# Moving the RMS scaling of the attention values from the ScalarE PSUM copy to the GpSimd pass that places them in the value matrix

A Trainium2 kernel in raw Bass, reviewed for correctness before it was run.

## The reference

~~~python
import numpy as np
import jax
import jax.numpy as jnp
def _softmax(x, axis=-1):
    return jax.nn.softmax(x, axis=axis)
def _gelu(x):
    return jax.nn.gelu(x, approximate=True)
def _silu(x):
    return jax.nn.silu(x)
def _sigmoid(x):
    return jax.nn.sigmoid(x)
def _layernorm(x, axis=-1, eps=1e-05):
    m = jnp.mean(x, axis=axis, keepdims=True)
    v = jnp.var(x, axis=axis, keepdims=True)
    return (x - m) / jnp.sqrt(v + eps)
def _scatter_add(tgt, idx, src, axis=0):
    return tgt.at[idx].add(src)
def _segment_sum(src, seg, n):
    return jax.ops.segment_sum(src, seg, n)
kernel_name = 'mk_seq_postln_d1_jaxref_r8_f08679'
def setup_inputs(seed: int=0):
    np.random.seed(seed)
    _w = jnp.asarray
    def _L0_attn_setup():
        import jax, jax.numpy as jnp
        import numpy as np
        N_EMBD = 128
        N_HEAD = 16
        HEAD_DIM = N_EMBD // N_HEAD
        KV_RANK = 32
        Q_RANK = 64
        ROPE_DIM = 32
        B, T = (2, 256)
        EPS = 1e-06
        def _rope_tables(T, dim):
            inv_freq = 1.0 / 10000.0 ** (np.arange(0, dim, 2, dtype=np.float32) / dim)
            t = np.arange(T, dtype=np.float32)
            freqs = np.outer(t, inv_freq)
            emb = np.concatenate([freqs, freqs], -1)
            return (jnp.asarray(np.cos(emb)), jnp.asarray(np.sin(emb)))
        def _apply_rope(x, cos, sin):
            d2 = x.shape[-1] // 2
            x1, x2 = (x[..., :d2], x[..., d2:])
            rot = jnp.concatenate([-x2, x1], axis=-1)
            return x * cos[None, None, :, :] + rot * sin[None, None, :, :]
        key = jax.random.key(seed)
        ks = jax.random.split(key, 10)
        def w(k, fan_in, fan_out):
            return jax.random.normal(k, (fan_in, fan_out), dtype=jnp.float32) * fan_in ** (-0.5)
        return {'x': jax.random.normal(ks[0], (B, T, N_EMBD), dtype=jnp.float32), 'W_kv': w(ks[1], N_EMBD, KV_RANK), 'g_kv': jnp.ones((KV_RANK,), dtype=jnp.float32), 'W_kdec': w(ks[2], KV_RANK, N_HEAD * HEAD_DIM), 'W_vdec': w(ks[3], KV_RANK, N_HEAD * HEAD_DIM), 'W_q': w(ks[4], N_EMBD, Q_RANK), 'W_qdec': w(ks[5], Q_RANK, N_HEAD * HEAD_DIM), 'W_krope': w(ks[6], N_EMBD, N_HEAD * ROPE_DIM), 'W_qrope': w(ks[7], Q_RANK, N_HEAD * ROPE_DIM), 'W_o': w(ks[8], N_HEAD * HEAD_DIM, N_EMBD)}
    _L0_attn_in = _L0_attn_setup()
    def _L0_ffn_setup():
        import jax, jax.numpy as jnp
        import numpy as np
        E = 16
        G = 4
        EPG = E // G
        K = 4
        TOPK_GROUP = 2
        PER_GROUP_K = K // TOPK_GROUP
        def _route(xf, router_w, correction_bias):
            S = xf.shape[0]
            logits = xf @ router_w.T
            scores = jax.nn.sigmoid(logits)
            sb = scores + correction_bias
            grp_top = jax.lax.top_k(sb.reshape(S, G, EPG), PER_GROUP_K)[0]
            group_scores = grp_top.sum(axis=-1)
            _, group_idx = jax.lax.top_k(group_scores, TOPK_GROUP)
            group_mask = jnp.zeros((S, G), sb.dtype).at[jnp.arange(S)[:, None], group_idx].set(1.0)
            score_mask = jnp.broadcast_to(group_mask[:, :, None], (S, G, EPG)).reshape(S, E)
            masked = jnp.where(score_mask > 0, sb, -jnp.inf)
            _, topk_idx = jax.lax.top_k(masked, K)
            w = jnp.take_along_axis(scores, topk_idx, axis=1)
            w = w / (w.sum(axis=-1, keepdims=True) + 1e-20)
            return (topk_idx, w, scores)
        key = jax.random.key(seed)
        ks = jax.random.split(key, 9)
        B, T, C, H, HS = (2, 128, 128, 32, 256)
        std = 0.02
        return {'x': jax.random.normal(ks[0], (B, T, C), jnp.float32), 'router_w': jax.random.normal(ks[1], (E, C), jnp.float32) * std, 'correction_bias': jnp.zeros((E,), jnp.float32), 'gate_w': jax.random.normal(ks[2], (E, C, H), jnp.float32) * std, 'up_w': jax.random.normal(ks[3], (E, C, H), jnp.float32) * std, 'down_w': jax.random.normal(ks[4], (E, H, C), jnp.float32) * std, 'shared_gate_w': jax.random.normal(ks[5], (HS, C), jnp.float32) * std, 'shared_up_w': jax.random.normal(ks[6], (HS, C), jnp.float32) * std, 'shared_down_w': jax.random.normal(ks[7], (C, HS), jnp.float32) * std}
    _L0_ffn_in = _L0_ffn_setup()
    _d = {'L0_attn_x': _L0_attn_in['x'], 'L0_attn_W_kv': _L0_attn_in['W_kv'], 'L0_attn_g_kv': _L0_attn_in['g_kv'], 'L0_attn_W_kdec': _L0_attn_in['W_kdec'], 'L0_attn_W_vdec': _L0_attn_in['W_vdec'], 'L0_attn_W_q': _L0_attn_in['W_q'], 'L0_attn_W_qdec': _L0_attn_in['W_qdec'], 'L0_attn_W_krope': _L0_attn_in['W_krope'], 'L0_attn_W_qrope': _L0_attn_in['W_qrope'], 'L0_attn_W_o': _L0_attn_in['W_o'], 'L0_ffn_router_w': _L0_ffn_in['router_w'], 'L0_ffn_correction_bias': _L0_ffn_in['correction_bias'], 'L0_ffn_gate_w': _L0_ffn_in['gate_w'], 'L0_ffn_up_w': _L0_ffn_in['up_w'], 'L0_ffn_down_w': _L0_ffn_in['down_w'], 'L0_ffn_shared_gate_w': _L0_ffn_in['shared_gate_w'], 'L0_ffn_shared_up_w': _L0_ffn_in['shared_up_w'], 'L0_ffn_shared_down_w': _L0_ffn_in['shared_down_w']}
    _x0 = _d['L0_attn_x']
    _d['L0_attn_x'] = jax.random.normal(jax.random.fold_in(jax.random.key(seed), 1), (16, 512, 128), dtype=_x0.dtype)
    del _x0
    return _d
def reference(L0_attn_x, L0_attn_W_kv, L0_attn_g_kv, L0_attn_W_kdec, L0_attn_W_vdec, L0_attn_W_q, L0_attn_W_qdec, L0_attn_W_krope, L0_attn_W_qrope, L0_attn_W_o, L0_ffn_router_w, L0_ffn_correction_bias, L0_ffn_gate_w, L0_ffn_up_w, L0_ffn_down_w, L0_ffn_shared_gate_w, L0_ffn_shared_up_w, L0_ffn_shared_down_w):
    def _L0_attn_ref(x, W_kv, g_kv, W_kdec, W_vdec, W_q, W_qdec, W_krope, W_qrope, W_o):
        import jax, jax.numpy as jnp
        import numpy as np
        N_EMBD = 128
        N_HEAD = 16
        HEAD_DIM = N_EMBD // N_HEAD
        KV_RANK = 32
        Q_RANK = 64
        ROPE_DIM = 32
        B, T = (2, 256)
        EPS = 1e-06
        def _rope_tables(T, dim):
            inv_freq = 1.0 / 10000.0 ** (np.arange(0, dim, 2, dtype=np.float32) / dim)
            t = np.arange(T, dtype=np.float32)
            freqs = np.outer(t, inv_freq)
            emb = np.concatenate([freqs, freqs], -1)
            return (jnp.asarray(np.cos(emb)), jnp.asarray(np.sin(emb)))
        def _apply_rope(x, cos, sin):
            d2 = x.shape[-1] // 2
            x1, x2 = (x[..., :d2], x[..., d2:])
            rot = jnp.concatenate([-x2, x1], axis=-1)
            return x * cos[None, None, :, :] + rot * sin[None, None, :, :]
        Bx, Tx, C = x.shape
        kv_c = x @ W_kv
        kv_c = kv_c * jax.lax.rsqrt(jnp.mean(kv_c * kv_c, axis=-1, keepdims=True) + EPS) * g_kv
        q_c = x @ W_q
        def heads(y, d):
            return y.reshape(Bx, Tx, N_HEAD, d).transpose(0, 2, 1, 3)
        k_content = heads(kv_c @ W_kdec, HEAD_DIM)
        v = heads(kv_c @ W_vdec, HEAD_DIM)
        q_content = heads(q_c @ W_qdec, HEAD_DIM)
        k_rope = heads(x @ W_krope, ROPE_DIM)
        q_rope = heads(q_c @ W_qrope, ROPE_DIM)
        cos, sin = _rope_tables(Tx, ROPE_DIM)
        q_rope = _apply_rope(q_rope, cos, sin)
        k_rope = _apply_rope(k_rope, cos, sin)
        q = jnp.concatenate([q_content, q_rope], axis=-1)
        k = jnp.concatenate([k_content, k_rope], axis=-1)
        scale = 1.0 / jnp.sqrt(jnp.float32(q.shape[-1]))
        scores = jnp.einsum('bhqd,bhkd->bhqk', q, k) * scale
        causal = jnp.tril(jnp.ones((Tx, Tx), dtype=bool))
        scores = jnp.where(causal[None, None], scores, jnp.float32(-jnp.inf))
        attn = jax.nn.softmax(scores, axis=-1)
        out = jnp.einsum('bhqk,bhkd->bhqd', attn, v)
        out = out.transpose(0, 2, 1, 3).reshape(Bx, Tx, N_HEAD * HEAD_DIM)
        return out @ W_o
    def _L0_ffn_ref(x, router_w, correction_bias, gate_w, up_w, down_w, shared_gate_w, shared_up_w, shared_down_w):
        import jax, jax.numpy as jnp
        import numpy as np
        E = 16
        G = 4
        EPG = E // G
        K = 4
        TOPK_GROUP = 2
        PER_GROUP_K = K // TOPK_GROUP
        def _route(xf, router_w, correction_bias):
            S = xf.shape[0]
            logits = xf @ router_w.T
            scores = jax.nn.sigmoid(logits)
            sb = scores + correction_bias
            grp_top = jax.lax.top_k(sb.reshape(S, G, EPG), PER_GROUP_K)[0]
            group_scores = grp_top.sum(axis=-1)
            _, group_idx = jax.lax.top_k(group_scores, TOPK_GROUP)
            group_mask = jnp.zeros((S, G), sb.dtype).at[jnp.arange(S)[:, None], group_idx].set(1.0)
            score_mask = jnp.broadcast_to(group_mask[:, :, None], (S, G, EPG)).reshape(S, E)
            masked = jnp.where(score_mask > 0, sb, -jnp.inf)
            _, topk_idx = jax.lax.top_k(masked, K)
            w = jnp.take_along_axis(scores, topk_idx, axis=1)
            w = w / (w.sum(axis=-1, keepdims=True) + 1e-20)
            return (topk_idx, w, scores)
        B, T, C = x.shape
        S = B * T
        xf = x.reshape(S, C)
        sg = xf @ shared_gate_w.T
        su = xf @ shared_up_w.T
        shared_out = jax.nn.silu(sg) * su @ shared_down_w.T
        topk_idx, w, _scores = _route(xf, router_w, correction_bias)
        combine = jnp.zeros((S, E), xf.dtype).at[jnp.arange(S)[:, None], topk_idx].add(w)
        g = jnp.einsum('sc,ech->esh', xf, gate_w)
        u = jnp.einsum('sc,ech->esh', xf, up_w)
        h = jax.nn.silu(g) * u
        hw = h * combine.T[:, :, None]
        routed = jnp.einsum('esh,ehc->sc', hw, down_w)
        return (shared_out + routed).reshape(B, T, C)
    x = L0_attn_x
    x = _layernorm(x + _L0_attn_ref(x, L0_attn_W_kv, L0_attn_g_kv, L0_attn_W_kdec, L0_attn_W_vdec, L0_attn_W_q, L0_attn_W_qdec, L0_attn_W_krope, L0_attn_W_qrope, L0_attn_W_o), axis=-1)
    x = _layernorm(x + _L0_ffn_ref(x, L0_ffn_router_w, L0_ffn_correction_bias, L0_ffn_gate_w, L0_ffn_up_w, L0_ffn_down_w, L0_ffn_shared_gate_w, L0_ffn_shared_up_w, L0_ffn_shared_down_w), axis=-1)
    return x
_drawn_inputs = setup_inputs
def setup_inputs(seed=0):
    import zlib
    import numpy as np
    out = dict(_drawn_inputs(seed))
    spreads = {'L0_attn_g_kv': (1.0, 0.2), 'L0_ffn_correction_bias': (0.0, 0.8)}
    factors = {'L0_ffn_router_w': 8.0,
     'L0_ffn_gate_w': 8.0,
     'L0_ffn_up_w': 8.0,
     'L0_ffn_down_w': 8.0,
     'L0_ffn_shared_gate_w': 6.955,
     'L0_ffn_shared_up_w': 6.856,
     'L0_ffn_shared_down_w': 6.902}
    for name, (base, spread) in spreads.items():
        noise = np.random.default_rng([zlib.crc32(name.encode()), seed]).standard_normal(out[name].shape)
        drawn = base * np.exp(spread * noise) if base else spread * noise
        out[name] = jnp.asarray(drawn.astype(out[name].dtype))
    for name, factor in factors.items():
        out[name] = (out[name] * factor).astype(out[name].dtype)
    return out
~~~

## The kernel before

This version passed the check below.

Parts that the change does not touch are left out, as marked.

~~~python
import concourse.bass as bass
from concourse import mybir
from contextlib import ExitStack
B, T, C = 16, 512, 128
NH, HD, RD = 16, 8, 32
FD = HD + RD
QR, KR = 64, 32
E, NG, HE = 16, 4, 32
EG = E // NG
TOPG, TOPK = 2, 4
HS = 256
P = 128
NT = T // P
RMS_EPS, LN_EPS = 1e-6, 1e-5
BH = P // FD
FR = BH * FD
SLOTS = (2 * NH + BH - 1) // BH * BH
FB = SLOTS // BH
HG = 4
GROUPS = NH // HG
PAIRS = NH // 2
SCALE = 1.0 / float(FD) ** 0.5
HIDDEN = -1e30
SLOT = 32
VW = HD + 1
PS = 5
MAX_STEPS = (((0, 3, 0),), ((0, 2, 0), (0, 0, 384)), ((1, 3, 0),), ((1, 2, 0), (1, 0, 384)),
             ((0, 1, 0), (1, 1, 256)))
EXP_STEPS = (((0, 0, 0),), ((0, 1, 0), (0, 3, 384)), ((1, 0, 0),), ((1, 1, 0), (1, 3, 384)),
             ((0, 2, 0), (1, 2, 256)))
SB = PS * PAIRS
HALVES = 2
CHUNKS = 6
AHEAD = 13
# ... lines 35 to 71 left out
STEADY = steady_steps()
ITEMS = {phase: [item for item in STEADY if item[1] in batches] for phase, batches in
         (("before", (1,)), ("first", (0, 1)), ("steady", (-1, 0, 1)), ("last", (-1, 0)), ("after", (-1,)))}
SCRATCH = ("turn_x", "latents", "k_rope", "q_rope", "contents", "features", "turn_heads",
           "project_out", "turn_x1", "logits")
SCRATCH_BANKS = (2, 3)
# ... lines 78 to 84 left out
def slots_of(n, i, half):
    heads = [h for h in range(NH * half // HALVES, NH * (half + 1) // HALVES) if (n * NH + h) % BH == i]
    return heads[0], heads[-1] + 1, (n * NH + heads[0]) // BH, (n * NH + heads[-1]) // BH + 1
STACKED = 16 * CHUNKS * BH
def after(engine, semaphore, value):
    if not isinstance(value, int) or value > 0:
        engine.wait_ge(semaphore, value)
def mla_moe_kernel(nc, x, w_qkv, w_kvdec, g_kv, w_qdec, w_krope, w_qrope, w_o, router, bias,
                   gate, up, down, sgate, sup, sdown, cos, sin, out, x1_dram, x1t_dram, cw_dram):
    f32, f32r, bf16 = mybir.dt.float32, mybir.dt.float32r, mybir.dt.bfloat16
    ALU, ACT, AX = mybir.AluOpType, mybir.ActivationFunctionType, mybir.AxisListType
    ctx = ExitStack()
    def sb(name, shape, dt=f32):
        return ctx.enter_context(nc.sbuf_tensor(name, shape, dt))
    def sem(name):
        return ctx.enter_context(nc.semaphore(name))
    with ctx:
# ... lines 102 to 105 left out
        wqd = sb("wqd", [QR, P])
        wkr = sb("wkr", [P, RD * NH])
        wqr = sb("wqr", [QR, RD * NH])
        wo = sb("wo", [P, C])
        rw = sb("rw", [P, E])
# ... lines 111 to 124 left out
        ms = sb("ms", [P, NT])
        rr = sb("rr", [P, NT])
        feat = sb("feat", [P, 2, SLOTS, FD])
        turned = [sb("tk", [P, NH, RD]), sb("tq", [P, NH, RD])]
        hi = sb("hi", [P, FB, T], f32r)
        lo = sb("lo", [P, FB, T], f32r)
        ks = sb("ks", [P, NH, T], f32r)
        qs = sb("qs", [P, NH, T], f32r)
        vn = sb("vn", [P, NT, NH, HD])
        va = sb("va", [P, NT, NH * VW + SLOT - VW])
        probs = sb("probs", [P, 2, 2 * PS, T])
        nm = sb("nm", [P, 2, NT, HG])
        rows = sb("rows", [HG, 1, 2, T], f32r)
        ot = sb("ot", [P, T])
        rs = sb("rs", [P, NT, HG])
        on = sb("on", [P, NT, NH, HD])
        st6 = sb("st6", [P, NT, 6])
        mv = sb("mv", [P, NT, 2])
# ... lines 143 to 159 left out
        psum = ctx.enter_context(nc.psum_tensor("psum", [P, 8, T], f32))
# ... lines 161 to 163 left out
        CONSTS = 9
# ... lines 165 to 170 left out
        s_rr = sem("inverse_rms_ready")
        s_vn = sem("next_values_copied")
        s_va = sem("values_in_place")
        s_rope = sem("rotary_added")
        s_hi = sem("high_parts_ready")
# ... lines 176 to 198 left out
        FE = E * HE
        FH = FE + HS
        HB = FH // P
        arena = probs[:, :, :, :].rearrange("p a s t -> p (a s t)")
        taken = [0]
        def view(size):
            taken[0] += size
            return arena[:, taken[0] - size:taken[0]]
        wge, wue, wsh, wdn = view(FE), view(FE), view(2 * HS), view(FH)
        xd = [view(NT * C).rearrange("p (n d) -> p n d", n=NT) for _ in range(2)]
        xdt = [view(T) for _ in range(2)]
        cwd = [view(NT * E).rearrange("p (n e) -> p n e", n=NT) for _ in range(2)]
        act_out = [view(FH) for _ in range(2)]
        hid = [view(FH) for _ in range(2)]
        hidt = [view(FH).rearrange("p (k t) -> p k t", k=HB) for _ in range(2)]
        zd = [view(NT * C).rearrange("p (n d) -> p n d", n=NT) for _ in range(2)]
        yd = [v[:, :, :] for v in (xn, x1)]
        s_we = sem("expert_matrices_loaded")
        s_dx = [sem(f"chunk_loaded{q}") for q in range(2)]
        s_g = sem("gates_made")
        s_u = sem("hidden_made")
        s_act = sem("gates_activated")
        s_hid = sem("hidden_multiplied")
        s_hw = sem("hidden_weighted")
        s_ht = sem("hidden_transposed")
        s_hta = sem("hidden_copied_by_scalar")
        s_htv = sem("hidden_copied_by_vector")
        s_yd = sem("down_projected")
        s_zd = sem("residual_added")
        s_vd = sem("chunk_variance_ready")
        s_rd = sem("chunk_rstd_ready")
        s_od = sem("chunk_normalised")
        s_out = [sem(f"chunk_stored{q}") for q in range(2)]
        s_dvd = sem("dve_chain_of_experts")
        block = ctx.enter_context(nc.Block())
        @block.sync
        def _(sp):
            for dst, src in ((wqkv[:, :], w_qkv), (wkvd[QR:QR + KR, 0:2 * P], w_kvdec), (gkv[QR:QR + KR, :], g_kv),
                             (wqd[:, :], w_qdec), (wkr[:, :], w_krope), (wqr[:, :], w_qrope),
                             (wo[:, :], w_o), (rw[:, :], router),
                             (bias_sb[:, :], bias.partition_broadcast(P)),
                             (cos_sb[:, :, :], cos.rearrange("(n p) d -> p n d", p=P)),
                             (sin_sb[:, :, :], sin.rearrange("(n p) d -> p n d", p=P))):
                sp.dma_start(dst, src).then_inc(s_w, 16)
            def attend(b, phase):
                use = scratch_uses(b, phase)
                for item in ITEMS[phase]:
                    kind, d, u, k = item
                    c = b + d
                    if kind == "load_x":
                        after(sp, s_qct, c)
                        sp.dma_start(xn[:, :, :], x[c].rearrange("(n p) d -> p n d", p=P)).then_inc(s_x, 16)
                    elif kind == "load_residual":
                        after(sp, s_x1, NT * c)
                        sp.dma_start(xr[:, :, :], x[c].rearrange("(n p) d -> p n d", p=P)).then_inc(s_xr, 16)
                    elif kind == "stack":
                        if k == 0:
                            if u == 0:
                                n, made = use[("features", 1, NT - 1, 2)]
                                after(sp, s_read[n], made)
                            after(sp, s_exp, SB * c - (SB // 2 if u == 0 else 0))
                        n, part = k // 3, k % 3
                        stack, source = ((ks, (hi, lo, hi)), (qs, (hi, hi, lo)))[n]
                        for i in range(BH):
                            h0, h1, f0, f1 = slots_of(n, i, u)
                            sp.dma_start(stack[part * FD:part * FD + FD, h0:h1:BH, :].bitcast(f32),
                                         source[part][i * FD:i * FD + FD, f0:f1, :].bitcast(f32)).then_inc(s_stk[u], 16)
                    elif kind == "rows":
                        after(sp, s_mh, GROUPS * c + u + 1)
                        after(sp, s_ml, GROUPS * c + u + 1)
                        for n in range(2):
                            sp.dma_start(qs[3 * FD + n:3 * FD + n + 1, HG * u:HG * u + HG, :].bitcast(f32),
                                         rows[:, 0, n, :].bitcast(f32)).then_inc(s_row[u], 16)
                    elif kind == "turn_x1":
                        after(sp, s_x1, NT * c + NT)
                        sp.dma_start(x1_dram[c].rearrange("(n p) d -> p n d", p=P), x1[:, :, :]).then_inc(s_kept, 16)
                    elif kind == "logits":
                        n, made = use[("turn_x1", -1, 0, 0)]
                        after(sp, s_read[n], made)
                        sp.dma_start(x1t_dram[c], x1t[:, :]).then_inc(s_keptt, 16)
                    elif kind == "route" and u == 6:
                        after(sp, s_cw, c + 1)
                        sp.dma_start(cw_dram[c], cw[:, :, :].rearrange("p n e -> p (n e)")).then_inc(s_keptw, 16)
            attend(-1, "before")
            attend(0, "first")
            with sp.Fori(1, B - 1) as b:
                attend(b, "steady")
            attend(B - 1, "last")
            attend(B, "after")
            sp.wait_ge(s_kept, 16 * B)
            sp.wait_ge(s_keptt, 16 * B)
            sp.wait_ge(s_keptw, 16 * B)
            sp.wait_ge(s_pv, GROUPS * B)
            for dst, src in ((wge, gate), (wue, up), (wsh[:, 0:HS], sgate), (wsh[:, HS:], sup),
                             (wdn[:, 0:FE].rearrange("p (k c) -> p k c", c=C), down.rearrange("(k p) c -> p k c", p=P)),
                             (wdn[:, FE:].rearrange("p (k c) -> p k c", c=C), sdown.rearrange("(k p) c -> p k c", p=P))):
                sp.dma_start(dst, src).then_inc(s_we, 16)
            with sp.Fori(0, B // 2) as i:
                for q in range(2):
                    b = 2 * i + q
                    sp.wait_ge(s_u, NT * 2 * i)
                    sp.wait_ge(s_zd, NT * 2 * i)
                    sp.dma_start(xd[q], x1_dram[b].rearrange("(n p) d -> p n d", p=P)).then_inc(s_dx[q], 16)
                    sp.dma_start(xdt[q], x1t_dram[b]).then_inc(s_dx[q], 16)
                    sp.dma_start(cwd[q].rearrange("p n e -> p (n e)"), cw_dram[b]).then_inc(s_dx[q], 16)
                for q in range(2):
                    b = 2 * i + q
                    sp.wait_ge(s_od, NT * b + NT)
                    sp.dma_start(out[b].rearrange("(n p) d -> p n d", p=P), yd[q]).then_inc(s_out[q], 16)
            for q in range(2):
                sp.wait_ge(s_out[q], 16 * (B // 2))
        @block.gpsimd
        def _(pool):
            pool.memset(ident[:, :], 0.0).then_inc(s_zero, 1)
            pool.memset(identb[:, :], 0.0).then_inc(s_zero, 1)
            pool.memset(maskb[:, :], 0.0).then_inc(s_zero, 1)
            pool.memset(lower[:, :, :], 0.0).then_inc(s_zero, 1)
            pool.memset(feat[:, :, 2 * NH:, :], 0.0).then_inc(s_zero, 1)
            pool.memset(ones[:, :], 1.0).then_inc(s_const, 1)
            pool.memset(mhalf[:, :], -0.5).then_inc(s_const, 1)
            pool.wait_ge(s_zero, 5)
            for m in (ident, identb):
                pool.affine_select(out=m[:, :], in_=m[:, :], compare_op=ALU.not_equal, fill=1.0, base=0,
                                   pattern=[[-1, P]], channel_multiplier=1).then_inc(s_const, 1)
            pool.affine_select(out=maskb[:, :], in_=maskb[:, :], compare_op=ALU.is_ge, fill=HIDDEN, base=0,
                               pattern=[[-1, P]], channel_multiplier=1).then_inc(s_const, 1)
            pool.affine_select(out=lower[:, :, :], in_=lower[:, :, :], compare_op=ALU.is_ge, fill=1.0, base=0,
                               pattern=[[-1, E], [1, E]], channel_multiplier=0).then_inc(s_const, 1)
            def attend(b, phase):
                use = scratch_uses(b, phase)
                for item in ITEMS[phase]:
                    kind, d, u, k = item
                    c = b + d
                    if kind == "contents":
                        after(pool, s_ms, NT * c + u + 1)
                        pool.tensor_tensor(out=rr[:, u:u + 1], in0=ms[:, u:u + 1], in1=mhalf[:, 0:1],
                                           op=ALU.pow).then_inc(s_rr, 1)
                    elif kind in ("k_rope", "q_rope"):
                        n = kind == "q_rope"
                        bank, made = use[item]
                        after(pool, s_read[bank], made)
                        rope = feat[:, u % 2, NH * n:NH * n + NH, HD:]
                        pool.tensor_tensor(out=rope, in0=rope, in1=turned[n][:, :, :], op=ALU.add).then_inc(s_rope, 1)
                    elif kind == "values":
                        after(pool, s_pv, GROUPS * c)
                        after(pool, s_vn, NT * c + NT)
                        pool.tensor_copy(va[:, :, 0:NH * VW].rearrange("p n (h d) -> p n h d", h=NH)[:, :, :, 0:HD],
                                         vn[:, :, :, :]).then_inc(s_va, 1)
                    elif kind == "exp" and k == PS - 1:
                        after(pool, s_msk, 3 * (PAIRS * c + u))
                        after(pool, s_exp, PS * (PAIRS * c + u) + PS)
                        pool.tensor_tensor(out=tick[:, 1:2], in0=mhalf[:, 0:1], in1=mhalf[:, 0:1], op=ALU.add)
                        at = probs[:, (u // 2) % 2, :, :]
                        s = PS * (u % 2)
                        for part in (at[:, s:s + 4, 0:P], at[:, s + 1:s + 4:2, 3 * P:4 * P],
                                     at[:, s + 4, :].rearrange("p (a c) -> p a c", a=2)[:, :, 0:P]):
                            pool.affine_select(out=part, in_=part, compare_op=ALU.is_ge, fill=0.0, base=0,
                                               pattern=[[0, part.shape[1]], [1, P]],
                                               channel_multiplier=-1).then_inc(s_msk, 1)
                    elif kind == "x1":
                        after(pool, s_var, c + 1)
                        pool.tensor_tensor(out=rstd[:, :], in0=ve[:, :], in1=mhalf[:, :], op=ALU.pow).then_inc(s_rstd, 1)
            attend(-1, "before")
            attend(0, "first")
            with pool.Fori(1, B - 1) as b:
                attend(b, "steady")
            attend(B - 1, "last")
            attend(B, "after")
            with pool.Fori(0, B // 2) as i:
                for q in range(2):
                    pool.wait_ge(s_dx[q], 48 * i + 48)
                    for t in range(NT):
                        n = NT * (2 * i + q) + t
                        pool.wait_ge(s_hid, 2 * n + 2)
                        h = hid[t % 2][:, 0:FE].rearrange("p (e k) -> p e k", e=E)
                        pool.tensor_tensor(out=h, in0=h, in1=cwd[q][:, t, :].unsqueeze(2).to_broadcast([P, E, HE]),
                                           op=ALU.mult).then_inc(s_hw, 1)
                    pool.wait_ge(s_vd, 2 * i + q + 1)
                    pool.tensor_tensor(out=rstd[:, :], in0=ve[:, :], in1=mhalf[:, :], op=ALU.pow).then_inc(s_rd, 1)
        @block.scalar
        def _(act):
            act.wait_ge(s_const, CONSTS)
            def attend(b, phase):
                use = scratch_uses(b, phase)
                for item in ITEMS[phase]:
                    kind, d, u, k = item
                    c = b + d
                    if item in use:
                        n, made = use[item]
                        bank = psum[:, SCRATCH_BANKS[n], :]
                    if kind == "turn_x":
                        after(act, s_made[n], made)
                        act.activation(xt[:, :], bank, ACT.Copy).then_inc(s_read[n], 1)
                    elif kind == "latents":
                        after(act, s_made[n], made)
                        act.activation(qct[:, :], bank[0:QR + KR, :], ACT.Copy).then_inc(s_qct, 1)
                        act.activation(sq[:, :], bank[0:QR + KR, :], ACT.Square).then_inc(s_read[n], 1)
                    elif kind == "contents":
                        after(act, s_va, c)
                        after(act, s_rr, NT * c + u + 1)
                        parts = bank[:, 0:3 * P].rearrange("p (n h d) -> p n h d", n=3, h=NH)
                        act.activation(vn[:, u, :, :], parts[:, 2, :, :], ACT.Copy,
                                       scale=rr[:, u:u + 1]).then_inc(s_vn, 1)
                        act.activation(feat[:, u % 2, NH:2 * NH, 0:HD], parts[:, 0, :, :], ACT.Copy)
                        act.activation(feat[:, u % 2, 0:NH, 0:HD], parts[:, 1, :, :], ACT.Copy,
                                       scale=rr[:, u:u + 1]).then_inc(s_read[n], 1)
                    elif kind == "features":
                        if u == 0 and k == 0:
                            for half in range(HALVES):
                                after(act, s_stk[half], STACKED * c)
                        after(act, s_made[n], made)
                        f0, f1 = 4 * k, min(4 * k + 4, FB)
                        act.activation(hi[0:FR, f0:f1, u * P:u * P + P],
                                       bank[0:FR, 0:(f1 - f0) * P].rearrange("p (f t) -> p f t", t=P),
                                       ACT.Copy).then_inc(s_hi, 1)
                    elif kind == "exp":
                        m = PS * u + k
                        if m % (2 * PS) == 0:
                            after(act, s_pv, GROUPS * c + u // 2 - 1)
                        after(act, s_st, SB * c + m + 1)
                        act.activation(probs[:, (u // 2) % 2, PS * (u % 2) + k, :], psum[:, 4 + m % 2, :], ACT.Exp,
                                       scale=SCALE).then_inc(s_exp, 1)
                    elif kind == "rows":
                        after(act, s_row[(u - 1) % GROUPS], 32 * c + 32 if u else 32 * c)
                        after(act, s_nmt, GROUPS * c + u + 1)
                        act.activation(rows[:, 0, 0, :], psum[0:HG, 7, :], ACT.Copy).then_inc(s_mh, 1)
                    elif kind == "pv":
                        after(act, s_otr, GROUPS * c + u)
                        after(act, s_pv, GROUPS * c + u + 1)
                        act.activation(ot[:, :], psum[:, 6, :], ACT.Copy).then_inc(s_oc, 1)
                    elif kind == "turn_heads":
                        after(act, s_keptt, 16 * c)
                        after(act, s_made[n], made)
                        act.activation(ont[:, :], bank, ACT.Copy).then_inc(s_read[n], 1)
                    elif kind == "turn_x1":
                        after(act, s_made[n], made)
                        act.activation(x1t[:, :], bank, ACT.Copy).then_inc(s_read[n], 1)
                    elif kind == "logits":
                        after(act, s_cw, c)
                        after(act, s_made[n], made)
                        act.activation(sc[:, :, :], bank[:, 0:NT * E].rearrange("p (n e) -> p n e", n=NT), ACT.Exp,
                                       scale=-1.0).then_inc(s_read[n], 1)
            attend(-1, "before")
            attend(0, "first")
            with act.Fori(1, B - 1) as b:
                attend(b, "steady")
            attend(B - 1, "last")
            attend(B, "after")
            def copy_hidden(n, t):
                act.wait_ge(s_ht, n + 1)
                act.activation(hidt[t % 2][:, 0:4, :], psum[:, 6, :].rearrange("p (k t) -> p k t", k=4),
                               ACT.Copy).then_inc(s_hta, 1)
            with act.Fori(0, B // 2) as i:
                for m in range(2 * NT):
                    n = 2 * NT * i + m
                    p = m % 2
                    act.wait_ge(s_g, n + 1)
                    act.wait_ge(s_hid, 2 * (n - 1) if m >= 2 else 2 * NT * 2 * i)
                    act.activation(act_out[p][:, 0:FE], psum[:, 3 * p, :], ACT.Silu).then_inc(s_act, 1)
                    if m:
                        copy_hidden(n - 1, m - 1)
                    act.wait_ge(s_u, n + 1)
                    act.activation(act_out[p][:, FE:FH], psum[:, 3 * p + 2, 0:HS], ACT.Silu).then_inc(s_act, 1)
                copy_hidden(2 * NT * i + 2 * NT - 1, 2 * NT - 1)
        @block.vector
        def _(dve):
            dve.memset(ks[96:P, :, :].bitcast(f32), 1.0).then_inc(s_const, 1)
            dve.memset(va[:, :, :], 1.0).then_inc(s_const, 1)
            dve.wait_ge(s_w, 16 * 11)
            dve.tensor_scalar(wkvg[QR:QR + KR, :], wkvd[QR:QR + KR, 0:2 * P], gkv[QR:QR + KR, 0:1], None,
                              ALU.mult).then_inc(s_const, 1)
            LINKS = 37
            def attend(b, phase):
                use = scratch_uses(b, phase)
                linked = [0]
                def link(ins):
                    linked[0] += 1
                    ins.then_inc(s_dve, 1)
                    after(dve, s_dve, LINKS * (b - 1) + linked[0])
                def ranks(out_, mine, other, gt, eq, low):
                    dve.tensor_tensor(gt, other, mine, ALU.is_gt)
                    link(dve.tensor_tensor(eq, other, mine, ALU.is_equal))
                    link(dve.tensor_tensor(eq, eq, low, ALU.mult))
                    link(dve.tensor_tensor(gt, gt, eq, ALU.add))
                    link(dve.tensor_reduce(out_, gt, AX.X, ALU.add))
                for item in ITEMS[phase]:
                    kind, d, u, k = item
                    c = b + d
                    if item in use:
                        n, made = use[item]
                        bank = psum[:, SCRATCH_BANKS[n], :]
                    if kind in ("k_rope", "q_rope"):
                        which = kind == "q_rope"
                        after(dve, s_rope, 2 * (NT * c + u - 1) + which + 1)
                        after(dve, s_made[n], made)
                        src = bank.rearrange("p (h d) -> p h d", h=NH)
                        H = RD // 2
                        dve.tensor_tensor(feat[:, u % 2, NH * which:NH * which + NH, HD:], src,
                                          cos_sb[:, u, :].unsqueeze(1).to_broadcast([P, NH, RD]), ALU.mult)
                        for a_, c_ in ((0, H), (H, 0)):
                            a = dve.tensor_tensor(turned[which][:, :, a_:a_ + H], src[:, :, c_:c_ + H],
                                                  sin_sb[:, u, a_:a_ + H].unsqueeze(1).to_broadcast([P, NH, H]), ALU.mult)
                        a.then_inc(s_read[n], 1)
                    elif kind == "contents":
                        after(dve, s_made[n], made)
                        dve.tensor_scalar(ms[:, u:u + 1], bank[:, 3 * P:3 * P + 1], 1.0 / KR, RMS_EPS,
                                          ALU.mult, ALU.add).then_inc(s_ms, 1)
                    elif kind == "features":
                        after(dve, s_hi, 3 * (NT * c + u) + k + 1)
                        f0, f1 = 4 * k, min(4 * k + 4, FB)
                        dve.tensor_tensor(lo[0:FR, f0:f1, u * P:u * P + P],
                                          bank[0:FR, 0:(f1 - f0) * P].rearrange("p (f t) -> p f t", t=P),
                                          hi[0:FR, f0:f1, u * P:u * P + P].bitcast(f32), ALU.subtract).then_inc(s_read[n], 1)
                    elif kind == "max":
                        m = PS * u + k
                        g = u // 2
                        if m % (2 * PS) == 0:
                            after(dve, s_nmt, GROUPS * c + g - 1)
                        after(dve, s_mx, SB * c + m + 1)
                        if k == PS - 1:
                            a = dve.tensor_reduce(nm[:, g % 2, 1, 2 * (u % 2):2 * (u % 2) + 2],
                                                  psum[:, m % 2, :].rearrange("p (a c) -> p a c", a=2), AX.X, ALU.max, negate=True)
                        else:
                            for i, qt, c0 in MAX_STEPS[k]:
                                h = 2 * (u % 2) + i
                                a = dve.tensor_reduce(nm[:, g % 2, qt, h:h + 1], psum[:, m % 2, c0:c0 + (qt + 1) * P],
                                                      AX.X, ALU.max, negate=True)
                        a.then_inc(s_mxr, 1)
                    elif kind == "rows":
                        after(dve, s_mh, GROUPS * c + u + 1)
                        dve.tensor_tensor(rows[:, 0, 1, :], psum[0:HG, 7, :], rows[:, 0, 0, :].bitcast(f32),
                                          ALU.subtract).then_inc(s_ml, 1)
                    elif kind == "turn":
                        after(dve, s_otr, GROUPS * c + u + 1)
                        heads = psum[:, 7, :].rearrange("p (n h c) -> p n h c", n=NT, h=HG)
                        dve.reciprocal(rs[:, :, :].unsqueeze(3), heads[:, :, :, HD:HD + 1]).then_inc(s_rs, 1)
                        after(dve, s_rs, GROUPS * c + u + 1)
                        dve.tensor_tensor(on[:, :, HG * u:HG * u + HG, :], heads[:, :, :, 0:HD],
                                          rs[:, :, :].unsqueeze(3).to_broadcast([P, NT, HG, HD]),
                                          ALU.mult).then_inc(s_on, 1)
                    elif kind == "project_out":
                        after(dve, s_xr, 16 * c + 16)
                        after(dve, s_made[n], made)
                        dve.tensor_tensor(z[:, :, :], bank.rearrange("p (n d) -> p n d", n=NT), xr[:, :, :],
                                          ALU.add).then_inc(s_read[n], 1)
                        after(dve, s_read[n], made)
                        for t in range(NT):
                            a = dve.bn_stats(st6[:, t, :], z[:, t, :])
# ... lines 547 to 550 left out
                        link(a)
                        dve.tensor_scalar(ve[:, :].unsqueeze(2), mv[:, :, 1:2], LN_EPS, None, ALU.add).then_inc(s_var, 1)
                    elif kind == "x1":
                        after(dve, s_rstd, c + 1)
                        after(dve, s_kept, 16 * c)
                        for t in range(NT):
                            dve.tensor_scalar(x1[:, t, :], z[:, t, :], mv[:, t, 0:1], rstd[:, t:t + 1], ALU.subtract,
                                              ALU.mult).then_inc(s_x1, 1)
                    elif kind == "route" and u == 0:
                        n, made = use[("logits", -1, 0, 0)]
# ... lines 561 to 563 left out
                        link(dve.tensor_tensor(sbias[:, :, :], sc[:, :, :],
                                               bias_sb[:, :].unsqueeze(1).to_broadcast([P, NT, E]), ALU.add))
                        four = sbias[:, :, :].rearrange("p n (g e) -> p (n g) e", g=NG)
                        a0, a1, a2, a3 = (four[:, :, i:i + 1] for i in range(EG))
                        s0, s1, s2, s3, s4, s5 = (t2[:, i, :].unsqueeze(2) for i in range(6))
                        dve.tensor_tensor(s0, a0, a1, ALU.max)
                        dve.tensor_tensor(s1, a0, a1, ALU.min)
# ... lines 571 to 577 left out
                    elif kind == "route" and u == 1:
                        gs = t2[:, 0, :].rearrange("p (n g) -> p n g", n=NT)
                        NG2 = [P, NT, NG, NG]
                        gt, eq = (v[:, 0:NG, :].rearrange("p n (g f) -> p n g f", g=NG) for v in (above, equal))
                        ranks(gmask[:, :, :], gs.unsqueeze(3).to_broadcast(NG2), gs.unsqueeze(2).to_broadcast(NG2),
                              gt, eq, lower[:, 0:NG, 0:NG].unsqueeze(1).to_broadcast(NG2))
                        link(dve.tensor_scalar(gmask[:, :, :], gmask[:, :, :], TOPG - 0.5, -3e38, ALU.is_gt, ALU.mult))
                        link(dve.tensor_tensor(masked[:, :, :].rearrange("p n (g e) -> p (n g) e", g=NG),
                                               sbias[:, :, :].rearrange("p n (g e) -> p (n g) e", g=NG),
                                               gmask[:, :, :].rearrange("p n g -> p (n g)").unsqueeze(2).to_broadcast([P, NT * NG, EG]),
                                               ALU.add))
                    elif kind == "route" and u < 6:
                        v = masked[:, u - 2, :]
                        ranks(rank[:, u - 2, :], v.unsqueeze(2).to_broadcast([P, E, E]), v.unsqueeze(1).to_broadcast([P, E, E]),
                              above[:, :, :], equal[:, :, :], lower[:, :, :])
                    elif kind == "route":
                        link(dve.tensor_scalar(rank[:, :, :], rank[:, :, :], TOPK - 0.5, None, ALU.is_lt))
                        link(dve.tensor_tensor(rank[:, :, :], rank[:, :, :], sc[:, :, :], ALU.mult))
                        link(dve.tensor_reduce(wsum[:, 0, :], rank[:, :, :], AX.X, ALU.add))
                        link(dve.tensor_scalar(wsum[:, 0, :], wsum[:, 0, :], 1e-20, None, ALU.add))
                        link(dve.reciprocal(wsum[:, 1, :], wsum[:, 0, :]))
                        after(dve, s_keptw, 16 * c)
                        dve.tensor_tensor(cw[:, :, :], rank[:, :, :], wsum[:, 1, :].unsqueeze(2).to_broadcast([P, NT, E]),
                                          ALU.mult).then_inc(s_cw, 1)
                assert linked[0] in (0, LINKS)
            attend(-1, "before")
# ... lines 604 to 608 left out
            DLINKS = 4
            with dve.Fori(0, B // 2) as i:
# ... lines 611 to 622 left out
                def norm(q):
# ... lines 624 to 631 left out
                    linkx(a)
                    dve.tensor_scalar(ve[:, :].unsqueeze(2), mv[:, :, 1:2], LN_EPS, None, ALU.add).then_inc(s_vd, 1)
                    dve.wait_ge(s_rd, b + 1)
                    dve.wait_ge(s_out[q], 16 * i)
                    for t in range(NT):
                        dve.tensor_scalar(yd[q][:, t, :], zd[q][:, t, :], mv[:, t, 0:1], rstd[:, t:t + 1],
                                          ALU.subtract, ALU.mult).then_inc(s_od, 1)
                for m in range(2 * NT):
                    n, p = 2 * NT * i + m, m % 2
# ... lines 641 to 645 left out
                    for c in range(2):
                        dve.wait_ge(s_act, 2 * n + c + 1)
                        dve.wait_ge(s_u, n + 1)
                        a, b_, src = ((0, FE, psum[:, 3 * p + 1, :]), (FE, FH, psum[:, 3 * p + 2, HS:]))[c]
                        dve.tensor_tensor(hid[p][:, a:b_], src, act_out[p][:, a:b_], ALU.mult).then_inc(s_hid, 1)
                    if m == NT:
                        norm(0)
# ... lines 653 to 656 left out
        def _(pe):
            pe.wait_ge(s_w, 16 * 11)
            pe.wait_ge(s_const, CONSTS)
            def attend(b, phase):
# ... lines 661 to 663 left out
                for item in ITEMS[phase]:
# ... lines 665 to 731 left out
                    elif kind == "pv":
                        if u == 0:
                            after(pe, s_va, c + 1)
                        after(pe, s_msk, 6 * (GROUPS * c + u) + 6)
                        after(pe, s_oc, GROUPS * c + u)
                        for kt in range(NT):
                            for j in range(HG):
# ... lines 739 to 742 left out
                                h = HG * u + j
                                a = pe.matmul(psum[SLOT * j:SLOT * j + SLOT, 6, kt * P:T], va[:, kt, h * VW:h * VW + SLOT],
                                              probs[:, u % 2, slot, c0:c0 + w], start=kt == 0, stop=kt == NT - 1)
                        a.then_inc(s_pv, 1)
# ... lines 747 to 816 left out
def kernel(**inputs):
# ... lines 818 to 850 left out
    for name, v in arrays.items():
        sent["in_" + name] = _np.ascontiguousarray(v)
        args.append(nc.dram_tensor("in_" + name, v.shape, f32, kind="ExternalInput").ap())
    args.append(nc.dram_tensor("out_0", (B, T, C), f32, kind="ExternalOutput").ap())
    args.append(nc.dram_tensor("x1_kept", (B, T, C), f32, kind="Internal").ap())
    args.append(nc.dram_tensor("x1t_kept", (B, C, T), f32, kind="Internal").ap())
    args.append(nc.dram_tensor("weights_kept", (B, P, NT * E), f32, kind="Internal").ap())
# ... lines 858 to 861 left out
~~~

## The change

The values must already be moved from the staging tile `vn` into the strided layout of `va` on GpSimd, so the change lets that pass also apply the per-token inverse RMS. ScalarE now evacuates the raw value projection from PSUM without a per-partition scale. GpSimd then multiplies `vn` by `rr`, broadcast over heads and head dimension, instead of copying. The result in `va` should be the same, with less work on the engine that also computes the exponentials.

~~~diff
--- before.py
+++ after.py
@@ -341,10 +341,11 @@
                         pool.tensor_tensor(out=rope, in0=rope, in1=turned[n][:, :, :], op=ALU.add).then_inc(s_rope, 1)
                     elif kind == "values":
                         after(pool, s_pv, GROUPS * c)
                         after(pool, s_vn, NT * c + NT)
-                        pool.tensor_copy(va[:, :, 0:NH * VW].rearrange("p n (h d) -> p n h d", h=NH)[:, :, :, 0:HD],
-                                         vn[:, :, :, :]).then_inc(s_va, 1)
+                        pool.tensor_tensor(out=va[:, :, 0:NH * VW].rearrange("p n (h d) -> p n h d", h=NH)[:, :, :, 0:HD],
+                                           in0=vn[:, :, :, :], in1=rr[:, :].unsqueeze(2).unsqueeze(3).to_broadcast([P, NT, NH, HD]),
+                                           op=ALU.mult).then_inc(s_va, 1)
                     elif kind == "exp" and k == PS - 1:
                         after(pool, s_msk, 3 * (PAIRS * c + u))
                         after(pool, s_exp, PS * (PAIRS * c + u) + PS)
                         pool.tensor_tensor(out=tick[:, 1:2], in0=mhalf[:, 0:1], in1=mhalf[:, 0:1], op=ALU.add)
@@ -396,10 +397,9 @@
                     elif kind == "contents":
                         after(act, s_va, c)
                         after(act, s_rr, NT * c + u + 1)
                         parts = bank[:, 0:3 * P].rearrange("p (n h d) -> p n h d", n=3, h=NH)
-                        act.activation(vn[:, u, :, :], parts[:, 2, :, :], ACT.Copy,
-                                       scale=rr[:, u:u + 1]).then_inc(s_vn, 1)
+                        act.activation(vn[:, u, :, :], parts[:, 2, :, :], ACT.Copy).then_inc(s_vn, 1)
                         act.activation(feat[:, u % 2, NH:2 * NH, 0:HD], parts[:, 0, :, :], ACT.Copy)
                         act.activation(feat[:, u % 2, 0:NH, 0:HD], parts[:, 1, :, :], ACT.Copy,
                                        scale=rr[:, u:u + 1]).then_inc(s_read[n], 1)
                     elif kind == "features":
~~~

## The check

The check is the build for the chip, then a run in the instruction-level simulator with its race detector on. The run must end, and the outputs must be finite and agree with the reference within bounds. The ways it can end:

A. it passes
B. a data race: two accesses to the same memory (SBUF, PSUM or DRAM) that nothing orders, a PSUM bank conflict among them
C. a semaphore race: a wait that different increments can meet, or an increment or clear that is not ordered with a wait and can change what the wait sees
D. deadlock or hang: instructions wait on each other for ever, whether the build finds the cycle, the simulator stops, or the run times out
E. NaN or inf turns up in an output or on the way
F. wrong values: finite, but they differ from the reference by more than the check allows
G. a read of memory that was never written or still holds another tile's data, or an access out of bounds
H. the build refuses the kernel: no space, an operand or instruction that the hardware rules do not allow, or a check of the builder such as low-precision accumulation
I. the chip stops the program with an error

## The review, before the run

The main risk is the lifetime of `rr`. It is one `[P, NT]` tile with no second buffer. GpSimd writes column `u` in "contents". Before the change its last reader was ScalarE in the same "contents" item. Now GpSimd reads all four columns much later, in "values".

**Read after write on `rr`.** Both sides are on GpSimd. The Trainium skill's GPSIMD Engine Reference says program order is not a barrier between its cores, so a semaphore path is wanted. There is one. The write does `.then_inc(s_rr, 1)`, and ScalarE still runs `after(act, s_rr, NT * c + u + 1)` before its `vn` copy. That copy increments `s_vn`, and GpSimd waits `after(pool, s_vn, NT * c + NT)`. For c = 0 the wait is for 4, for c = 15 it is 64. Each needs all four copies of the batch, so all four `rr` columns have landed. No column is unwritten.

**Write after read on `rr`.** This is the place that deserves the least trust. "contents" of batch c+1 overwrites `rr[:, u:u+1]` after waiting only on `s_ms`. ScalarE's `after(act, s_va, c)` protects `vn`, but it comes after the `rr` write and does not protect `rr`. Safety rests on GpSimd reaching "values" of c before "contents" of c+1, tile 0, in its own stream. If the order were reversed, tile 0's values would carry the next batch's scale.

The item list is not shown, so this is inferred. "values" of c needs `s_pv >= 4c`, the end of batch c-1's product with the values. It must precede the first "pv" of c, which waits `s_va >= c + 1`. ScalarE cannot finish "contents" of c+1 until "values" of c is done. Listing "contents" first would therefore make ScalarE, the engine that also does the exponentials, wait in the middle of its work. A schedule tuned like this one should list "values" first.

With that order, an in-order engine reads `rr` before it rewrites it, and each core handles the same partitions in both instructions. A detector that demanded a semaphore even for a same-engine write after read could still object.

**Remaining ScalarE read of `rr`.** The third activation in "contents" still uses `scale=rr[:, u:u+1]`. It is behind the unchanged `s_rr` wait, and its completion increments `s_read[n]`, so that bank's reuse is unchanged.

**`vn`.** ScalarE writes it after `s_va >= c`. GpSimd reads it after `s_vn` and increments `s_va` on completion. There are still four increments of `s_vn` and one of `s_va` per batch, so no wait changes meaning.

**`va`.** It is written after `s_pv >= GROUPS * c`, so PE has finished with the old batch. PE reads it after `s_va >= c + 1`. Only columns `0:HD` of each head are multiplied, so the ones used for the row sums keep the value 1.0. The initial memset is ordered through `s_const`, ScalarE and `s_vn`.

**Shapes.** `out`, `in0` and `in1` are all `[128, 4, 16, 8]`. The output has three free dimensions with strides 167, 9 and 1. The broadcast has strides 1, 0, 0. VectorE already uses the same kind of operands in "turn" (`rs` broadcast over `HD`). All operands are SBUF fp32 starting at partition 0, and GpSimd touches no PSUM.

**Numerics.** Row n of `vn` holds token tile n, and `rr[:, n]` is that tile's scale on the same partitions. An fp32 copy followed by an fp32 multiply matches the scaled copy. The q and k content scaling is untouched.

**Deadlock.** No wait was added or moved. A two-input GpSimd operation is slower, which only shifts timing.

Chances: A 64, B 14, C 1, D 1, E 1, F 15, G 1, H 3, I 0.
Forecast: A.

## The result

The version failed with a data race.

~~~text
RaceCondition: Single-core race (core 0)
WRITE(rr) without proper synchronization with prior op READ(rr) which is Pool instruction #35, but this WRITE is only synchronized with Pool instructions through #28.
Prior Instruction I-425 :  PL TensorTensor wait:S[next_values_copied]>=4 out=[dt.float32@va_set:[[668, 128], [167, 4], [9, 16], [1, 8]]] in=[dt.float32@vn_set:[[512, 128], [1, 512]], dt.float32@rr_set:[[4, 128], [1, 4], [0, 16], [0, 8]]] op=AluOpType.mult  update:S[values_in_place]++1
Current Instruction I-427 :  PL TensorTensor wait:S[mean_square_ready]>=5 out=[dt.float32@rr_set:[[4, 128], [1, 1]]] in=[dt.float32@ms_set:[[4, 128], [1, 1]], dt.float32@mhalf_set:[[4, 128], [1, 1]]] op=AluOpType.pow  update:S[inverse_rms_ready]++1
~~~

## The repair

A later version passed the same check. Against the failing version:

~~~diff
--- before.py
+++ after.py
@@ -324,18 +324,20 @@
                                pattern=[[-1, P]], channel_multiplier=1).then_inc(s_const, 1)
             pool.affine_select(out=lower[:, :, :], in_=lower[:, :, :], compare_op=ALU.is_ge, fill=1.0, base=0,
                                pattern=[[-1, E], [1, E]], channel_multiplier=0).then_inc(s_const, 1)
             def attend(b, phase):
                 use = scratch_uses(b, phase)
                 for item in ITEMS[phase]:
                     kind, d, u, k = item
                     c = b + d
                     if kind == "contents":
+                        if u == 0:
+                            after(pool, s_va, c)
                         after(pool, s_ms, NT * c + u + 1)
                         pool.tensor_tensor(out=rr[:, u:u + 1], in0=ms[:, u:u + 1], in1=mhalf[:, 0:1],
                                            op=ALU.pow).then_inc(s_rr, 1)
                     elif kind in ("k_rope", "q_rope"):
                         n = kind == "q_rope"
                         bank, made = use[item]
                         after(pool, s_read[bank], made)
                         rope = feat[:, u % 2, NH * n:NH * n + NH, HD:]
                         pool.tensor_tensor(out=rope, in0=rope, in1=turned[n][:, :, :], op=ALU.add).then_inc(s_rope, 1)
~~~

## Why

The fault is a write after read on `rr` between two GpSimd instructions that no semaphore orders.

The change added a reader. "values" now passes `in1=rr[:, :].unsqueeze(2).unsqueeze(3).to_broadcast([P, NT, NH, HD])`, so one GpSimd instruction reads all four columns of `rr`. The next writer is "contents" of the following batch, `pool.tensor_tensor(out=rr[:, u:u + 1], ...)`. Before the write it waits only on `after(pool, s_ms, NT * c + u + 1)`.

The waits in the message name the trips. The prior instruction waits for `next_values_copied` at 4, and `NT * c + NT` is 4 for c = 0, so it is "values" of batch 0. The current one waits for `mean_square_ready` at 5, and `NT * c + u + 1` is 5 for c = 1, u = 0, so it is "contents" of batch 1, tile 0. The reader stands before the writer in GpSimd's stream, but the detector did not accept program order as completion. The reader is Pool instruction #35, and the writer's waits prove completion only through #28.

Completion of the read is announced by `s_va`. Before the repair, the waits on it in the printed code are `after(act, s_va, c)` on ScalarE and `after(pe, s_va, c + 1)` in "pv" on TensorE. ScalarE's wait is in "contents" of c, next to the wait for `s_rr`. The `rr` write itself makes that `s_rr` increment, so this wait guards `vn` and cannot hold the write back. The write is released by `s_ms`, which VectorE increments after `s_made`. The "contents" part of TensorE is left out, but the message shows that this path carries no completion of "values" of batch 0.

In the earlier version the last reader of `rr` was the third ScalarE activation of "contents", which increments `s_read[n]`. A later reuse of that scratch bank should wait for this, and `s_made` and `s_ms` follow from it. That chain is partly inferred, since the TensorE lines are left out; the passing check agrees with it. Moving the read to GpSimd's "values" took it out of that chain.

The repair adds `if u == 0: after(pool, s_va, c)` before the write. For c = 1 it waits for `s_va >= 1`, which is the increment that "values" of batch 0 makes on completion. For c = 15 it waits for 15. For c = 0 in Python the value is 0 and `after` emits nothing, which is right because no reader exists yet. Tiles 1 to 3 come later in the same stream, so they stand behind the same wait.

It cannot deadlock as long as "values" of c - 1 precedes "contents" of c in GpSimd's stream. The message shows that order for batches 0 and 1, and the repaired version ran to its end.

Both added lines belong to the cure, and nothing else was changed. They order the write behind the real completion of the read, so the hazard is removed and not merely hidden.

The evidence does not settle whether values were also wrong in the failing run, because the detector stopped first. It also does not show what instruction I-426 is.

## On a chip

Probably only the checker objects: by the Trainium skill's GPSIMD Engine Reference each core serves the same 16 partitions in every instruction and starts the next one when its share is finished, so each core should read its own rows of `rr` before it overwrites them. That page measures a stale read between different cores, not this same-core write after read, and nothing was run on a chip. If the two did overlap, values of the old batch would be scaled with the new batch's inverse RMS.

## The review in hindsight

The review named the exact place and then chose another letter. It said that "contents" of c+1 overwrites `rr` after waiting only on `s_ms`, that `s_va` on ScalarE does not protect `rr`, and that "A detector that demanded a semaphore even for a same-engine write after read could still object." It gave B 14.

The step that went wrong is "an in-order engine reads `rr` before it rewrites it, and each core handles the same partitions in both instructions." That may hold for the machine, but the check includes a race detector, and nothing printed showed it accepting program order between two GpSimd instructions. For the read after write the review asked for a semaphore path and found one; for the write after read it found none and settled for program order.

The kernel itself gave the hint. GpSimd waits on its own increments in `pool.wait_ge(s_zero, 5)` and `after(pool, s_msk, 3 * (PAIRS * c + u))`, and VectorE waits on itself in `link` and with `after(dve, s_rs, GROUPS * c + u + 1)`. The new reader had no such wait before the next write. Listing the waiters of `s_va` would have shown none on GpSimd, one on ScalarE that does not hold the `rr` write of tile 0 back, and one on TensorE whose place relative to the next "contents" is not printed.

The inferred order, "values" before the next "contents", was right, as the message shows for batches 0 and 1.

## What to carry to other kernels

When a read moves to another engine or to a later step, find the next writer of that buffer and trace a semaphore path from the completion of the new read to that write. Waits that covered the old reader need not cover the new one. Here both sides sat on GpSimd in hand-synchronised code, and program order did not satisfy this race detector; a wait on the reader's own completion semaphore did. If the kernel already waits on its own engine elsewhere, treat a same-engine reuse without such a wait as a suspect.
